# A change to a kernel

A Trainium2 kernel in Tile. Each change is traced through the code before it is run; then its result is given, and at the end why.

## The inputs

From the reference program:

~~~python
kernel_name = 'mk_gnn_preln_d1_gnn_r8_8262ed'
_drawn_inputs = setup_inputs
def setup_inputs(seed: int=0):
    np.random.seed(seed)
    _w = jnp.asarray
    def _rec_inputs():
        import jax
        import jax.numpy as jnp
        _gk = jax.random.key(seed)
        x = -0.0002117 + 1 * jax.random.normal(jax.random.fold_in(_gk, 1), (6250, 512), jnp.float32)
        src = jax.random.randint(jax.random.fold_in(_gk, 2), (100000,), 0, 6250, jnp.int32)
        dst = jax.random.randint(jax.random.fold_in(_gk, 3), (100000,), 0, 6250, jnp.int32)
        _o = jnp.argsort(dst, stable=True)
        src = src[_o]
        dst = dst[_o]
        return (x, src, dst)
    x, src, dst = _rec_inputs()
    def _L0_gnn_setup():
        import jax, jax.numpy as jnp
        import numpy as np
        N = 6250
        E = 20000
        D = 512
        H = 512
        NEG_SLOPE = 0.01
        def _cheb_norm(src, dst, n):
            deg = jax.ops.segment_sum(jnp.ones((src.shape[0],), jnp.float32), src, num_segments=n)
            dinv = jnp.where(deg > 0, jax.lax.rsqrt(jnp.maximum(deg, 1.0)), 0.0)
            return -dinv[src] * dinv[dst]
        def _cheb_conv(x, src, dst, norm, W0, W1, b):
            def prop(h):
                return jax.ops.segment_sum(h[src] * norm[:, None], dst, num_segments=x.shape[0])
            out = x @ W0
            tx1 = prop(x)
            out = out + tx1 @ W1
            return out + b
        def _layer_norm(x, gamma, beta, eps=1e-05):
            mu = jnp.mean(x, axis=-1, keepdims=True)
            var = jnp.mean(jnp.square(x - mu), axis=-1, keepdims=True)
            return (x - mu) * jax.lax.rsqrt(var + eps) * gamma + beta
        key = jax.random.key(seed)
        ks = jax.random.split(key, 8)
        s_in = 1.0 / np.sqrt(D)
        s_h = 1.0 / np.sqrt(H)
        x = jax.random.normal(ks[0], (N, D), jnp.float32)
        edge_index = jax.random.randint(ks[1], (2, E), 0, N, dtype=jnp.int64)
        return {'x': x, 'W1_0': jax.random.normal(ks[2], (D, H), jnp.float32) * s_in, 'W1_1': jax.random.normal(ks[3], (D, H), jnp.float32) * s_in, 'b1': jnp.zeros((H,), jnp.float32), 'gamma': jnp.ones((H,), jnp.float32), 'beta': jnp.zeros((H,), jnp.float32), 'W2_0': jax.random.normal(ks[4], (H, H), jnp.float32) * s_h, 'W2_1': jax.random.normal(ks[5], (H, H), jnp.float32) * s_h, 'b2': jnp.zeros((H,), jnp.float32), 'edge_index': edge_index}
    _L0_gnn_all = _L0_gnn_setup()
    _L0_gnn_in = {k: v for k, v in _L0_gnn_all.items() if k in ('W1_0', 'W1_1', 'b1', 'gamma', 'beta', 'W2_0', 'W2_1', 'b2')}
    del _L0_gnn_all
    return {'x': x, 'src': src, 'dst': dst, 'L0_gnn_W1_0': _L0_gnn_in['W1_0'], 'L0_gnn_W1_1': _L0_gnn_in['W1_1'], 'L0_gnn_b1': _L0_gnn_in['b1'], 'L0_gnn_gamma': _L0_gnn_in['gamma'], 'L0_gnn_beta': _L0_gnn_in['beta'], 'L0_gnn_W2_0': _L0_gnn_in['W2_0'], 'L0_gnn_W2_1': _L0_gnn_in['W2_1'], 'L0_gnn_b2': _L0_gnn_in['b2']}
def setup_inputs(seed=0):
    import zlib
    import numpy as np
    out = dict(_drawn_inputs(seed))
    spreads = {'L0_gnn_b1': (0.0, 0.1),
     'L0_gnn_gamma': (1.0, 0.2),
     'L0_gnn_beta': (0.0, 0.1),
     'L0_gnn_b2': (0.0, 0.1)}
    factors = {}
    for name, (base, spread) in spreads.items():
        noise = np.random.default_rng([zlib.crc32(name.encode()), seed]).standard_normal(out[name].shape)
        drawn = base * np.exp(spread * noise) if base else spread * noise
        out[name] = jnp.asarray(drawn.astype(out[name].dtype))
    for name, factor in factors.items():
        out[name] = (out[name] * factor).astype(out[name].dtype)
    return out
~~~

## The kernel

This version passes the check below.

~~~python
import math
from contextlib import ExitStack
import concourse.bass as bass
import concourse.tile as tile
from concourse import mybir
from concourse._compat import with_exitstack
F32 = mybir.dt.float32
BF = mybir.dt.bfloat16
I32 = mybir.dt.int32
AF = mybir.ActivationFunctionType
OP = mybir.AluOpType
AX = mybir.AxisListType
DVE = mybir.EngineType.DVE
PE = mybir.EngineType.PE
POOL = mybir.EngineType.Pool
P = 128
EPS = 1e-5
SLOPE = 0.01
NO_NODE = 16384
LOADED = 8
Q = 32
NQ = P // Q
SPREAD = 3.2
def parts(r):
    return [(lo, hi) for lo, hi in ((0, r - r % 16), (r - r % 16, r)) if lo < hi]
def chunk_ranges(N, E):
    NC = -(-E // P)
    res = []
    for b in range(-(-N // P)):
        ends = [min(N, b * P + q * Q) for q in range(NQ + 1)]
        m = max(math.ceil(SPREAD * math.sqrt(E * (n / N) * (1 - n / N)) / P) for n in ends)
        res.append([(max(0, ends[q] * E // (N * P) - m),
                     min(NC, -(-ends[q + 1] * E // (N * P)) + m)) for q in range(NQ)])
    return res
@with_exitstack
def gnn_kernel(
    ctx: ExitStack,
    tc: tile.TileContext,
    x: bass.AP,
    src: bass.AP,
    dst: bass.AP,
    W1_0: bass.AP,
    W1_1: bass.AP,
    b1: bass.AP,
    gamma: bass.AP,
    beta: bass.AP,
    W2_0: bass.AP,
    W2_1: bass.AP,
    b2: bass.AP,
    out: bass.AP,
):
    nc = tc.nc
    N, D = x.shape
    E = src.shape[0]
    NB = -(-N // P)
    EP = 125
    EJ = E // EP
    assert EP * EJ == E and D % P == 0 and NB <= P and N < NO_NODE
    KD = D // P
    NC = -(-E // P)
    NG = -(-NC // P)
    TAIL = E % P
    ranges = chunk_ranges(N, E)
    NK = max(hi - lo for r in ranges for lo, hi in r)
    rows = [min(P, N - i * P) for i in range(NB)]
    const = ctx.enter_context(tc.tile_pool(name="const", bufs=1))
    dram = ctx.enter_context(tc.tile_pool(name="dram", bufs=1, space=bass.MemoryType.DRAM))
    def dup(ap, n):
        return bass.AP(tensor=ap.tensor, offset=ap.offset, ap=[[0, n], [1, ap.shape[0]]])
    tab = [dram.tile([NB * P, D], F32, name=f"tab{i}") for i in range(2)]
    h_tab = dram.tile([NB * P, D], F32, name="h_tab")
    ident = const.tile([P, P], F32, name="ident")
    iota_r = const.tile([P, P], F32, name="iota_r")
    ones = const.tile([P, P], F32, name="ones")
    eps = const.tile([P, 1], F32, name="eps")
    dinv = const.tile([P, NB], F32, name="dinv")
    ndinv = const.tile([P, NB], F32, name="ndinv")
    sdinv = const.tile([P, NB], F32, name="sdinv")
    rs_all = const.tile([P, NB], F32, name="rs_all")
    nb_all = const.tile([P, NB], F32, name="nb_all")
    bias1 = const.tile([P, D], F32, name="bias1")
    bias2 = const.tile([P, D], F32, name="bias2")
    gam = const.tile([P, D], F32, name="gam")
    bet = const.tile([P, D], F32, name="bet")
    sidx = const.tile([P, NG * P], I32, name="sidx")
    n_seen = const.tile([P, NQ * NB], F32, name="n_seen")
    w_sb = [const.tile([P, KD, D], F32, name=f"w{i}") for i in range(4)]
    diff = const.tile([P, P], F32, name="diff")
    dl_ps = ctx.enter_context(tc.tile_pool(name="dl_ps", bufs=1, space=bass.MemoryType.PSUM))
    dl = dl_ps.tile([P, NG * P], F32, name="dl")
    edges = ctx.enter_context(ExitStack())
    ep = edges.enter_context(tc.tile_pool(name="edges", bufs=1))
    src_i = ep.tile([EP, EJ], I32, name="src_i")
    nc.sync.dma_start(src_i, src.rearrange("(p j) -> p j", j=EJ))
    FG = NC // P - (E % (P * P) == 0)
    chunks = []
    for ids, fill, name in ((dst, NO_NODE, "dst_c"), (src, 0, "src_c")):
        t = ep.tile([P, NG, P], I32, name=name)
        nc.vector.memset(t[:, FG:, :], fill)
        nc.sync.dma_start(t[:, :FG, :], ids[: FG * P * P].rearrange("(g c e) -> c g e", c=P, e=P))
        whole = E // P - FG * P
        if whole:
            nc.sync.dma_start(t[:whole, FG, :],
                              ids[FG * P * P : (E // P) * P].rearrange("(c e) -> c e", e=P))
        if TAIL:
            nc.sync.dma_start(t[whole : whole + 1, FG, :TAIL],
                              ids[E - TAIL :].rearrange("(c e) -> c e", c=1))
        chunks.append(t)
    for t, w in zip(w_sb, (W1_1, W1_0, W2_1, W2_0)):
        nc.scalar.dma_start(t, w.rearrange("(k p) d -> p k d", p=P))
    for t, v in ((bias1, b1), (bias2, b2), (gam, gamma), (bet, beta)):
        nc.scalar.dma_start(t, dup(v, P))
    nc.gpsimd.iota(diff, pattern=[[1, P]], base=0, channel_multiplier=-1,
                   allow_small_or_imprecise_dtypes=True)
    nc.gpsimd.iota(iota_r, pattern=[[1, P]], base=0, channel_multiplier=0,
                   allow_small_or_imprecise_dtypes=True)
    nc.vector.tensor_single_scalar(ident, diff, 0.0, op=OP.is_equal)
    nc.vector.memset(ones, 1.0)
    nc.vector.memset(eps, EPS)
    nc.vector.memset(n_seen, 0.0)
    with tc.tile_pool(name="turn", bufs=1) as wp, tc.tile_pool(
        name="turn_ps", bufs=2, space=bass.MemoryType.PSUM
    ) as wps:
        for t, res in zip(chunks, (dl, sidx)):
            f = wp.tile([P, NG, P], F32, name="f", bufs=2)
            nc.vector.tensor_copy(f, t)
            for g in range(NG):
                if res is dl:
                    nc.tensor.transpose(dl[:, g * P : (g + 1) * P], f[:, g, :], ident)
                else:
                    fT = wps.tile([P, P], F32, name="fT")
                    nc.tensor.transpose(fT, f[:, g, :], ident)
                    nc.scalar.activation(sidx[:, g * P : (g + 1) * P], fT, AF.Copy)
    GJ = 16
    assert EJ % GJ == 0
    with tc.tile_pool(name="deg", bufs=1) as dp, tc.tile_pool(name="onehot", bufs=3) as ohp, tc.tile_pool(
        name="deg_ps", bufs=1, space=bass.MemoryType.PSUM
    ) as dps:
        iota_g = dp.tile([P, P, GJ], BF, name="iota_g")
        nc.gpsimd.iota(iota_g, pattern=[[1, P], [0, GJ]], base=0, channel_multiplier=0,
                       allow_small_or_imprecise_dtypes=True)
        half_i = dp.tile([EP, EJ], I32, name="half_i")
        s_lo = dp.tile([EP, EJ], BF, name="s_lo")
        s_hi = dp.tile([EP, EJ], BF, name="s_hi")
        nc.vector.tensor_single_scalar(half_i, src_i, P - 1, op=OP.bitwise_and)
        nc.vector.tensor_copy(s_lo, half_i)
        half_i2 = dp.tile([EP, EJ], I32, name="half_i2")
        nc.vector.tensor_single_scalar(half_i2, src_i, 7, op=OP.arith_shift_right)
        nc.vector.tensor_copy(s_hi, half_i2)
        deg = dps.tile([P, NB], F32, name="deg")
        for g in range(EJ // GJ):
            cols = slice(g * GJ, (g + 1) * GJ)
            lo = ohp.tile([EP, P, GJ], BF, name="lo")
            hi = ohp.tile([EP, NB, GJ], BF, name="hi")
            nc.vector.tensor_tensor(lo, s_lo[:, None, cols].to_broadcast([EP, P, GJ]),
                                    iota_g[:EP], op=OP.is_equal)
            nc.vector.tensor_tensor(hi, s_hi[:, None, cols].to_broadcast([EP, NB, GJ]),
                                    iota_g[:EP, :NB, :], op=OP.is_equal)
            for j in range(GJ):
                nc.tensor.matmul(deg, lo[:, :, j], hi[:, :, j], start=(g == 0 and j == 0),
                                 stop=(g == EJ // GJ - 1 and j == GJ - 1))
        root = dp.tile([P, NB], F32, name="root")
        some = dp.tile([P, NB], F32, name="some")
        nc.vector.tensor_scalar_max(root, deg, 1.0)
        nc.vector.tensor_single_scalar(some, deg, 0.0, op=OP.is_gt)
        nc.scalar.activation(root, root, AF.Sqrt)
        nc.vector.reciprocal(root, root)
        nc.vector.tensor_mul(dinv, root, some)
        nc.vector.tensor_scalar_mul(ndinv, dinv, -1.0)
        nc.vector.tensor_scalar_mul(sdinv, dinv, SLOPE)
    GB = 4
    with tc.tile_pool(name="t0", bufs=3) as pool:
        for i0 in range(0, NB, GB):
            g = [i for i in range(i0, min(NB, i0 + GB))]
            n = len(g)
            xt = pool.tile([P, GB, D], F32, name="xg")
            full = sum(rows[i] == P for i in g)
            if full:
                nc.sync.dma_start(xt[:, :full, :],
                                  x[i0 * P : (i0 + full) * P, :].rearrange("(i p) d -> p i d", p=P))
            if full < n:
                nc.vector.memset(xt[:, full:, :], 0.0)
                for lo, hi in parts(rows[g[-1]]):
                    nc.sync.dma_start(xt[lo:hi, full, :], x[g[-1] * P + lo : g[-1] * P + hi, :])
            st = pool.tile([P, GB, 6], F32, name="st")
            mv = pool.tile([P, GB, 2], F32, name="mv")
            for j in range(n):
                nc.vector.bn_stats(st[:, j, :], xt[:, j, :])
                nc.vector.bn_aggr(mv[:, j, :], st[:, j, :])
            sd = pool.tile([P, GB], F32, name="sd")
            nc.scalar.activation(sd[:, :n], mv[:, :n, 1], AF.Sqrt, bias=eps)
            rs = rs_all[:, i0 : i0 + n]
            nb = nb_all[:, i0 : i0 + n]
            nc.vector.reciprocal(rs, sd[:, :n])
            nc.vector.scalar_tensor_tensor(nb, mv[:, :n, 0], -1.0, rs, op0=OP.mult, op1=OP.mult)
            sc = pool.tile([P, 2, GB], F32, name="sc")
            nc.vector.tensor_mul(sc[:, 0, :n], rs, dinv[:, i0 : i0 + n])
            nc.vector.tensor_mul(sc[:, 1, :n], nb, dinv[:, i0 : i0 + n])
            t0 = pool.tile([P, GB, D], F32, name="t0")
            for j in range(n):
                nc.scalar.activation(t0[:, j, :], xt[:, j, :], AF.Relu, bias=sc[:, 1, j : j + 1],
                                     scale=sc[:, 0, j : j + 1])
            nc.sync.dma_start(tab[0][i0 * P : (i0 + n) * P, :].rearrange("(i p) d -> p i d", p=P),
                              t0[:, :n, :])
    edges.close()
    unseen = const.tile([1, 1], I32, name="unseen")
    usual_path(tc, locals())
    n_unseen = nc.values_load(unseen[0:1, 0:1], min_val=0, max_val=E,
                              skip_runtime_bounds_check_because="a count of edges")
    with tc.If(n_unseen > 0):
        general_path(tc, x, src, dst, bias1, bias2, gam, bet, w_sb, dinv, ndinv, ident, iota_r,
                     ones, eps, diff, out)
def usual_path(tc, have):
    nc = tc.nc
    (x, out, rows, tab, h_tab, sidx, dl, iota_r, w_sb, ident, eps, ones, dinv, ndinv, sdinv, rs_all, nb_all,
     bias1, bias2, gam, bet, n_seen, unseen, ranges, NK, N, E, D, NB, NC, KD) = (
        have[n] for n in ("x out rows tab h_tab sidx dl iota_r w_sb ident eps ones dinv ndinv sdinv rs_all "
                          "nb_all bias1 bias2 gam bet n_seen unseen ranges NK N E D NB NC KD").split())
    R = 44
    with ExitStack() as es:
        ring = es.enter_context(tc.tile_pool(name="ring", bufs=1))
        pool = es.enter_context(tc.tile_pool(name="main", bufs=2))
        psum = es.enter_context(tc.tile_pool(name="main_ps", bufs=2, space=bass.MemoryType.PSUM))
        zr = [ring.tile([P, D], F32, name=f"zr{i}") for i in range(R)]
        es.enter_context(tc.manual_schedule(engines={PE, POOL}))
        seen = 0
        def gather(layer, t):
            nc.gpsimd.indirect_dma_start(
                out=zr[t % R], out_offset=None, in_=tab[layer],
                in_offset=bass.IndirectOffsetOnAxis(ap=sidx[:, t : t + 1], axis=0))
        def transposed(h, tag):
            ps = psum.tile([P, KD, P], F32, name=f"{tag}_ps", bufs=1)
            for kc in range(KD):
                nc.tensor.transpose(ps[:, kc, :], h[:, kc * P : (kc + 1) * P], ident)
            hT = pool.tile([P, KD, P], F32, name=tag)
            return ps, hT
        def own(layer, b):
            r = rows[b]
            xt = pool.tile([P, D], F32, name="xt")
            if r < P:
                nc.vector.memset(xt, 0.0)
            for lo, hi in parts(r):
                nc.sync.dma_start(xt[lo:hi], x[b * P + lo : b * P + hi, :])
            h = pool.tile([P, D], F32, name="h")
            if layer == 0:
                nc.scalar.activation(h, xt, AF.Relu, bias=nb_all[:, b : b + 1], scale=rs_all[:, b : b + 1])
            else:
                nc.sync.dma_start(h, h_tab[b * P : (b + 1) * P, :])
            ps, hT = transposed(h, "hT")
            nc.scalar.activation(hT, ps, AF.Copy)
            if layer == 1 and b == NB - 1:
                nc.vector.tensor_add(xt, xt, bias2)
            return xt, hT
        def start_products(u_ps, hT, w0, kcs):
            for kc in kcs:
                nc.tensor.matmul(u_ps, hT[:, kc, :], w0[:, kc, :], start=(kc == 0), stop=False)
        def sums(layer, b):
            nonlocal seen
            rng = ranges[b]
            sel = pool.tile([P, NQ, NK, Q], F32, name="sel")
            node = pool.tile([P, NQ, Q], F32, name="node")
            nc.scalar.activation(node, iota_r.rearrange("p (q c) -> p q c", c=Q), AF.Copy, bias=float(b * P))
            n = rng[0][1] - rng[0][0]
            step = rng[1][0] - rng[0][0]
            if all(rng[q] == (rng[0][0] + q * step, rng[0][1] + q * step) for q in range(NQ)):
                dl0 = dl[:, rng[0][0] : rng[0][0] + 1]
                parts = [(sel[:, :, :n, :], node[:, :, None, :].to_broadcast([P, NQ, n, Q]),
                          bass.AP(tensor=dl0.tensor, offset=dl0.offset,
                                  ap=[dl0.ap[0], [step, NQ], [1, n], [0, Q]]))]
            else:
                parts = [(sel[:, q, : hi - lo, :], node[:, q, None, :].to_broadcast([P, hi - lo, Q]),
                          dl[:, lo:hi, None].to_broadcast([P, hi - lo, Q]))
                         for q, (lo, hi) in enumerate(rng)]
            for o, i, d in parts:
                nc.vector.tensor_tensor(o, d, i, op=OP.is_equal)
                if layer == 0:
                    held = pool.tile([P, NQ, NK, Q], BF, name="held")
                    nc.scalar.activation(held[:, : o.shape[1], : o.shape[2]] if len(o.shape) == 4
                                         else held[:, 0, : o.shape[1], :], o, AF.Copy,
                                         accum_out=n_seen[:, seen : seen + 1])
                    seen += 1
            ps = psum.tile([P, D], F32, name="ps")
            for s in range(NK):
                for q, (lo, hi) in enumerate(rng):
                    if lo + s < hi:
                        nc.tensor.matmul(ps[q * Q : (q + 1) * Q, :], sel[:, q, s, :], zr[(lo + s) % R],
                                         start=(s == 0), stop=(lo + s == hi - 1))
            agg = pool.tile([P, D], F32, name="agg")
            nc.scalar.activation(agg, ps, AF.Copy, scale=ndinv[:, b : b + 1])
            return agg
        def finish(layer, b, v, xt):
            if layer == 1:
                o = pool.tile([P, D], F32, name="o")
                if b < NB - 1:
                    nc.vector.tensor_add(v, v, bias2)
                nc.vector.tensor_add(o, v, xt)
                for lo, hi in parts(rows[b]):
                    nc.sync.dma_start(out[b * P + lo : b * P + hi, :], o[lo:hi])
                return
            nc.vector.tensor_add(v, v, bias1)
            st = pool.tile([P, 6], F32, name="st")
            mv = pool.tile([P, 2], F32, name="mv")
            nc.vector.bn_stats(st, v)
            nc.vector.bn_aggr(mv, st)
            sd = pool.tile([P, 1], F32, name="sd")
            nc.scalar.activation(sd, mv[:, 1:2], AF.Sqrt, bias=eps)
            rs = pool.tile([P, 1], F32, name="rs")
            nc.vector.scalar_tensor_tensor(v, v, mv[:, 0:1], gam, op0=OP.subtract, op1=OP.mult)
            nc.vector.reciprocal(rs, sd)
            nc.vector.scalar_tensor_tensor(v, v, rs, bet, op0=OP.mult, op1=OP.add)
            di = dinv[:, b : b + 1]
            t = pool.tile([P, D], F32, name="t")
            nc.scalar.activation(t, v, AF.Copy, scale=sdinv[:, b : b + 1])
            nc.vector.scalar_tensor_tensor(t, v, di, t, op0=OP.mult, op1=OP.max)
            nc.sync.dma_start(tab[1][b * P : (b + 1) * P, :], t)
            g = pool.tile([P, D], F32, name="g")
            nc.scalar.activation(g, v, AF.Copy, scale=SLOPE)
            nc.vector.tensor_tensor(g, v, g, op=OP.max)
            nc.sync.dma_start(h_tab[b * P : (b + 1) * P, :], g)
        for layer in range(2):
            w0, w1 = w_sb[2 * layer + 1], w_sb[2 * layer]
            t = 0
            for b in range(NB):
                ahead = ranges[b][0][0] + R
                assert max(hi for _, hi in ranges[b]) <= ahead
                while t < min(NC, ahead):
                    gather(layer, t)
                    t += 1
                if b == 0:
                    xt, hT = own(layer, 0)
                    u_ps = psum.tile([P, D], F32, name="u_ps")
                    start_products(u_ps, hT, w0, range(KD))
                if b + 1 < NB:
                    next_xt, hT = own(layer, b + 1)
                agg = sums(layer, b)
                if b + 1 < NB:
                    next_ps = psum.tile([P, D], F32, name="u_ps")
                    start_products(next_ps, hT, w0, range(KD // 2))
                aT_ps, aT = transposed(agg, "aT")
                nc.vector.tensor_copy(aT, aT_ps)
                if b + 1 < NB:
                    start_products(next_ps, hT, w0, range(KD // 2, KD))
                for kc in range(KD):
                    nc.tensor.matmul(u_ps, aT[:, kc, :], w1[:, kc, :], start=False, stop=(kc == KD - 1))
                finish(layer, b, u_ps, xt)
                xt, u_ps = next_xt, next_ps
            if layer == 0:
                total = pool.tile([P, 1], F32, name="total")
                nc.vector.tensor_reduce(total, n_seen, AX.X, OP.add)
                all_ps = psum.tile([P, KD, P], F32, name="aT_ps", bufs=1)
                nc.tensor.matmul(all_ps[0:1, 0, 0:1], total, ones[:, 0:1], start=True, stop=True)
                nc.vector.tensor_scalar(unseen, all_ps[0:1, 0, 0:1], -1.0, float(E), op0=OP.mult, op1=OP.add)
def general_path(tc, x, src, dst, bias1, bias2, gam, bet, w_sb, dinv, ndinv, ident, iota_r, ones, eps,
                 diff, out):
    ctx = ExitStack()
    nc = tc.nc
    N, D = x.shape
    E = src.shape[0]
    NB = -(-N // P)
    NC = -(-E // P)
    EP = 125
    EJ = E // EP
    KD = D // P
    NS = NC + NB - 1
    NG = -(-NS // P)
    TAIL = NC * P - E
    rows = [min(P, N - i * P) for i in range(NB)]
    const = ctx.enter_context(tc.tile_pool(name="g_const", bufs=1))
    dram = ctx.enter_context(tc.tile_pool(name="g_dram", bufs=1, space=bass.MemoryType.DRAM))
    z_tab = [dram.tile([N, D], F32, name=f"z_tab{i}") for i in range(2)]
    e_src = dram.tile([NC, P], I32, name="e_src")
    e_dst = dram.tile([NC, P], I32, name="e_dst")
    acc = const.tile([P, NB * D], F32, name="acc")
    dl = const.tile([P, NG * P], F32, name="dl_g")
    sidx = const.tile([P, NG * P], I32, name="sidx_g")
    brow = const.tile([1, NG * P], I32, name="brow")
    nc.vector.memset(acc[:, (NB - 1) * D :], 0.0)
    edges = ExitStack()
    ep = edges.enter_context(tc.tile_pool(name="g_edges", bufs=1))
    src_i = ep.tile([EP, EJ], I32, name="src_g")
    dst_i = ep.tile([EP, EJ], I32, name="dst_g")
    half_i = ep.tile([EP, EJ], I32, name="half_g")
    nc.sync.dma_start(src_i, src.rearrange("(p j) -> p j", j=EJ))
    nc.sync.dma_start(dst_i, dst.rearrange("(p j) -> p j", j=EJ))
    next_i = ep.tile([EP, 1], I32, name="next_i")
    nc.sync.dma_start(next_i[: EP - 1], dst[EJ:].rearrange("(p j) -> p j", j=EJ)[:, 0:1])
    dst_f = ep.tile([EP, EJ + 1], F32, name="dst_f")
    nc.vector.memset(dst_f[:, EJ:], float(NO_NODE))
    nc.vector.tensor_copy(dst_f[:, :EJ], dst_i)
    nc.vector.tensor_copy(dst_f[: EP - 1, EJ:], next_i[: EP - 1])
    counts = ep.tile([EP, NB + 2], F32, name="counts")
    scr = ep.tile([EP, EJ], F32, name="scr")
    nc.vector.memset(counts[:, 0:1], 0.0)
    nc.vector.memset(counts[:, NB : NB + 1], float(EJ))
    for b in range(1, NB):
        nc.vector.tensor_scalar(scr, dst_f[:, :EJ], float(b * P), None, op0=OP.is_lt, op1=OP.add,
                                accum_out=counts[:, b : b + 1])
    nc.vector.tensor_tensor(scr, dst_f[:, :EJ], dst_f[:, 1:], op=OP.is_gt)
    nc.vector.tensor_reduce(counts[:, NB + 1 :], scr, AX.X, OP.add)
    off = ep.tile([P, NB + 2], F32, name="off")
    cidx = ep.tile([P, NG], I32, name="cidx")
    b_lo = ep.tile([P, NG], F32, name="b_lo")
    unsorted = ep.tile([1, 1], I32, name="unsorted")
    with tc.tile_pool(name="step_ps", bufs=1, space=bass.MemoryType.PSUM) as sps:
        off_ps = sps.tile([P, NB + 2], F32, name="off_ps")
        nc.tensor.matmul(off_ps, ones[:EP, :], counts, start=True, stop=True)
        nc.vector.tensor_copy(off, off_ps)
        nc.vector.tensor_copy(unsorted, off[0:1, NB + 1 :])
        at = ep.tile([P, 2, NB], F32, name="at")
        at_i = ep.tile([P, 2, NB], I32, name="at_i")
        nc.vector.tensor_copy(at[:, 0, :], off[:, :NB])
        nc.vector.tensor_scalar_add(at[:, 1, :], off[:, 1 : NB + 1], -1.0)
        nc.vector.tensor_copy(at_i, at)
        at_s = ep.tile([P, 2, NB], I32, name="at_s")
        nc.vector.tensor_single_scalar(at_s, at_i, 7, op=OP.arith_shift_right)
        row = ep.tile([P, 2, NB], F32, name="row")
        nc.vector.tensor_copy(row, at_s)
        full = ep.tile([P, NB], F32, name="full")
        nc.vector.tensor_tensor(full, off[:, 1 : NB + 1], off[:, :NB], op=OP.is_gt)
        n_st = ep.tile([P, NB], F32, name="n_st")
        nc.vector.tensor_sub(n_st, row[:, 1, :], row[:, 0, :])
        nc.vector.scalar_tensor_tensor(n_st, n_st, 1.0, full, op0=OP.add, op1=OP.mult)
        ends = ep.tile([P, NB], F32, name="ends0")
        nc.vector.tensor_copy(ends, n_st)
        k = 1
        while k < NB:
            more = ep.tile([P, NB], F32, name=f"ends{k}")
            nc.vector.tensor_copy(more[:, :k], ends[:, :k])
            nc.vector.tensor_add(more[:, k:], ends[:, k:], ends[:, : NB - k])
            ends, k = more, 2 * k
        shift = ep.tile([P, NB], F32, name="shift")
        nc.vector.tensor_sub(shift, row[:, 0, :], ends)
        nc.vector.tensor_add(shift, shift, n_st)
        t_id = ep.tile([P, NG], F32, name="t_id")
        nc.gpsimd.iota(t_id, pattern=[[P, NG]], base=0, channel_multiplier=1,
                       allow_small_or_imprecise_dtypes=True)
        cmp = ep.tile([P, NG, NB], F32, name="cmp")
        wide = [P, NG, NB]
        nc.vector.tensor_tensor(cmp, ends[:, None, :].to_broadcast(wide),
                                t_id[:, :, None].to_broadcast(wide), op=OP.is_le)
        b_of = ep.tile([P, NG], F32, name="b_of")
        nc.vector.tensor_reduce(b_of, cmp, AX.X, OP.add)
        nc.vector.tensor_scalar_mul(b_lo, b_of, float(P))
        nc.vector.tensor_tensor(cmp, iota_r[:, None, :NB].to_broadcast(wide),
                                b_of[:, :, None].to_broadcast(wide), op=OP.is_equal)
        nc.vector.tensor_mul(cmp, cmp, shift[:, None, :].to_broadcast(wide))
        c_of = ep.tile([P, NG], F32, name="c_of")
        nc.vector.tensor_reduce(c_of, cmp, AX.X, OP.add)
        nc.vector.tensor_add(c_of, c_of, t_id)
        nc.vector.tensor_scalar_min(cidx, c_of, float(NC - 1))
        nc.vector.tensor_scalar_min(b_of, b_of, float(NB - 1))
        for g in range(NG):
            b_ps = sps.tile([1, P], F32, name="b_ps", bufs=2)
            nc.tensor.matmul(b_ps, b_of[:, g : g + 1], ident, start=True, stop=True)
            nc.vector.tensor_copy(brow[:, g * P : (g + 1) * P], b_ps)
    nc.sync.dma_start(e_src.rearrange("c e -> (c e)")[:E].rearrange("(p j) -> p j", j=EJ), src_i)
    nc.sync.dma_start(e_dst.rearrange("c e -> (c e)")[:E].rearrange("(p j) -> p j", j=EJ), dst_i)
    if TAIL:
        tail = ep.tile([1, 2, TAIL], I32, name="tail")
        nc.vector.memset(tail[:, 0, :], 0)
        nc.vector.memset(tail[:, 1, :], NO_NODE)
        nc.sync.dma_start(e_src[NC - 1 : NC, P - TAIL :], tail[:, 0, :])
        nc.sync.dma_start(e_dst[NC - 1 : NC, P - TAIL :], tail[:, 1, :])
    def layer_norm_stats(pool, v, r):
        st = pool.tile([P, 6], F32, name="st")
        mv = pool.tile([P, 2], F32, name="mv")
        nc.vector.bn_stats(st[:r], v)
        nc.vector.bn_aggr(mv[:r], st[:r])
        sd = pool.tile([P, 1], F32, name="sd")
        nc.scalar.activation(sd[:r], mv[:r, 1:2], AF.Sqrt, bias=eps[:r])
        rs = pool.tile([P, 1], F32, name="rs")
        nc.vector.reciprocal(rs[:r], sd[:r])
        return mv, rs
    def products(pool, psum, h, r, i, wz, wu, table, add):
        hT_ps = psum.tile([P, KD, P], F32, name="hT_ps")
        for kc in range(KD):
            nc.tensor.transpose(hT_ps[:, kc, :r], h[:r, kc * P : (kc + 1) * P], ident[:r, :r])
        hT = pool.tile([P, KD, P], F32, name="hT")
        nc.scalar.activation(hT[:, :, :r], hT_ps[:, :, :r], AF.Copy)
        z_ps = psum.tile([P, D], F32, name="z_ps")
        u_ps = psum.tile([P, D], F32, name="u_ps")
        for ps, w in ((z_ps, wz), (u_ps, wu)):
            for kc in range(KD):
                nc.tensor.matmul(ps[:r], hT[:, kc, :r], w[:, kc, :], start=(kc == 0), stop=(kc == KD - 1))
        z = pool.tile([P, D], F32, name="z")
        nc.scalar.activation(z[:r], z_ps[:r], AF.Copy, scale=dinv[:r, i : i + 1])
        nc.sync.dma_start(table[i * P : i * P + r, :], z[:r])
        nc.vector.tensor_add(acc[:r, i * D : (i + 1) * D], u_ps[:r], add)
    with tc.tile_pool(name="l1", bufs=2) as pool, tc.tile_pool(
        name="l1_ps", bufs=2, space=bass.MemoryType.PSUM
    ) as psum:
        for i, r in enumerate(rows):
            xt = pool.tile([P, D], F32, name="xt")
            nc.sync.dma_start(xt[:r], x[i * P : i * P + r, :])
            mv, rs = layer_norm_stats(pool, xt[:r], r)
            nb = pool.tile([P, 1], F32, name="nb")
            nc.vector.scalar_tensor_tensor(nb[:r], mv[:r, 0:1], -1.0, rs[:r], op0=OP.mult, op1=OP.mult)
            h = pool.tile([P, D], F32, name="h")
            nc.scalar.activation(h[:r], xt[:r], AF.Relu, bias=nb[:r], scale=rs[:r])
            products(pool, psum, h, r, i, w_sb[0], w_sb[1], z_tab[0], bias1[:r])
    n_off = nc.values_load(unsorted[0:1, 0:1], min_val=0, max_val=E,
                           skip_runtime_bounds_check_because="a count of edges")
    with tc.tile_pool(name="group", bufs=1) as gp, tc.tile_pool(
        name="group_ps", bufs=1, space=bass.MemoryType.PSUM
    ) as gps:
        with tc.If(n_off > 0):
            hi_f = gp.tile([EP, EJ], F32, name="hi_f")
            before = gp.tile([P, P], F32, name="before")
            place = gp.tile([P, NB], F32, name="place")
            nc.vector.tensor_single_scalar(half_i, dst_i, 7, op=OP.arith_shift_right)
            nc.vector.tensor_copy(hi_f, half_i)
            nc.vector.tensor_single_scalar(before, diff, 0.0, op=OP.is_gt)
            nc.vector.tensor_copy(place, off[:, :NB])
            with tc.For_i(0, EJ) as j:
                oh = gp.tile([EP, NB], F32, name="oh")
                nc.vector.tensor_tensor(oh, hi_f[:, bass.ds(j, 1)].to_broadcast([EP, NB]),
                                        iota_r[:EP, :NB], op=OP.is_equal)
                rank = gps.tile([P, NB], F32, name="rank")
                total = gps.tile([P, NB], F32, name="total")
                nc.tensor.matmul(rank, before[:EP, :], oh, start=True, stop=True)
                nc.tensor.matmul(total, ones[:EP, :], oh, start=True, stop=True)
                to = gp.tile([EP, NB], F32, name="to")
                nc.vector.tensor_add(to, rank[:EP], place[:EP])
                nc.vector.tensor_mul(to, to, oh)
                pos = gp.tile([EP, 1], F32, name="pos")
                nc.vector.tensor_reduce(pos, to, AX.X, OP.add)
                pos_i = gp.tile([EP, 1], I32, name="pos_i")
                nc.vector.tensor_copy(pos_i, pos)
                nc.vector.tensor_add(place, place, total)
                for tab, vals, name in ((e_src, src_i, "vs"), (e_dst, dst_i, "vd")):
                    v = gp.tile([EP, 1], I32, name=name)
                    nc.vector.tensor_copy(v, vals[:, bass.ds(j, 1)])
                    nc.gpsimd.indirect_dma_start(
                        out=tab.rearrange("c (e o) -> (c e) o", o=1),
                        out_offset=bass.IndirectOffsetOnAxis(ap=pos_i[:, :1], axis=0),
                        in_=v, in_offset=None)
    with tc.tile_pool(name="rows", bufs=3) as rp, tc.tile_pool(
        name="rows_ps", bufs=2, space=bass.MemoryType.PSUM
    ) as rps:
        for g in range(NG):
            cols = slice(g * P, (g + 1) * P)
            for tab, res in ((e_src, sidx), (e_dst, dl)):
                e_r = rp.tile([P, P], I32, name="e_r")
                nc.gpsimd.indirect_dma_start(
                    out=e_r, out_offset=None, in_=tab,
                    in_offset=bass.IndirectOffsetOnAxis(ap=cidx[:, g : g + 1], axis=0))
                e_f = rp.tile([P, P], F32, name="e_f")
                if res is dl:
                    nc.vector.tensor_scalar(e_f, e_r, b_lo[:, g : g + 1], None, op0=OP.subtract)
                else:
                    nc.vector.tensor_copy(e_f, e_r)
                eT = rps.tile([P, P], F32, name="eT")
                nc.tensor.transpose(eT, e_f, ident)
                nc.vector.tensor_copy(res[:, cols], eT)
    edges.close()
    def propagate(table, tag):
        with tc.tile_pool(name=f"p{tag}", bufs=4) as pool, tc.tile_pool(
            name=f"p{tag}_ps", bufs=4, space=bass.MemoryType.PSUM
        ) as psum:
            blocks = ()
            for t in range(NS):
                if t % LOADED == 0:
                    n = min(LOADED, NS - t)
                    _, blocks = nc.values_load_multi_w_load_instructions(
                        brow[0:1, t : t + n], engines=(DVE,), min_val=0, max_val=NB - 1,
                        skip_runtime_bounds_check_because="held to the last block above")
                b = blocks[t % LOADED]
                zr = pool.tile([P, D], F32, name="zr", bufs=12)
                nc.gpsimd.indirect_dma_start(
                    out=zr, out_offset=None, in_=table,
                    in_offset=bass.IndirectOffsetOnAxis(ap=sidx[:, t : t + 1], axis=0))
                sel = pool.tile([P, P], F32, name="sel")
                nc.vector.tensor_scalar(sel, iota_r, dl[:, t : t + 1], None, op0=OP.is_equal)
                ps = psum.tile([P, D], F32, name="ps")
                nc.tensor.matmul(ps, sel, zr, start=True, stop=True)
                block = acc[:, bass.ds(b * D, D)]
                nc.vector.scalar_tensor_tensor(block, ps, ndinv[:, bass.ds(b, 1)], block,
                                               op0=OP.mult, op1=OP.add)
    propagate(z_tab[0], 1)
    with tc.tile_pool(name="l2", bufs=3) as pool, tc.tile_pool(
        name="l2_ps", bufs=2, space=bass.MemoryType.PSUM
    ) as psum:
        for i, r in enumerate(rows):
            xt = pool.tile([P, D], F32, name="xt")
            nc.sync.dma_start(xt[:r], x[i * P : i * P + r, :])
            xb = pool.tile([P, D], F32, name="xb")
            nc.gpsimd.tensor_add(xb[:r], xt[:r], bias2[:r])
            v = acc[:r, i * D : (i + 1) * D]
            mv, rs = layer_norm_stats(pool, v, r)
            h = pool.tile([P, D], F32, name="h")
            nc.vector.scalar_tensor_tensor(h[:r], v, mv[:r, 0:1], gam[:r], op0=OP.subtract, op1=OP.mult)
            nc.vector.scalar_tensor_tensor(h[:r], h[:r], rs[:r], bet[:r], op0=OP.mult, op1=OP.add)
            nc.vector.scalar_tensor_tensor(h[:r], h[:r], SLOPE, h[:r], op0=OP.mult, op1=OP.max)
            products(pool, psum, h, r, i, w_sb[2], w_sb[3], z_tab[1], xb[:r])
    propagate(z_tab[1], 2)
    full_b = N // P
    STORE = 8
    for i in range(0, full_b, STORE):
        n = min(STORE, full_b - i)
        nc.sync.dma_start(
            out[i * P : (i + n) * P, :].rearrange("(i p) d -> p i d", p=P),
            acc[:, i * D : (i + n) * D].rearrange("p (i d) -> p i d", d=D))
    if full_b < NB:
        nc.sync.dma_start(out[full_b * P :, :], acc[: N - full_b * P, full_b * D :])
    ctx.close()
_INS = ['x', 'src', 'dst', 'L0_gnn_W1_0', 'L0_gnn_W1_1', 'L0_gnn_b1', 'L0_gnn_gamma', 'L0_gnn_beta',
        'L0_gnn_W2_0', 'L0_gnn_W2_1', 'L0_gnn_b2']
_OUTS = [((6250, 512), 'float32')]
def kernel(**inputs):
    import numpy as _np
    import concourse.bacc as _bacc
    import concourse.tile as _tile
    from concourse import mybir as _mybir
    from concourse.bass_utils import run_bass_kernel_spmd as _run
    nc = _bacc.Bacc("TRN2", target_bir_lowering=False, num_devices=1)
    arrays, args = {}, []
    for name in _INS:
        a = _np.ascontiguousarray(inputs[name])
        arrays[f"in_{name}_dram"] = a
        args.append(nc.dram_tensor(f"in_{name}_dram", a.shape, _mybir.dt.from_np(a.dtype), kind="ExternalInput").ap())
    for i, (shape, dtype) in enumerate(_OUTS):
        dt = _mybir.dt.from_np(_np.dtype(dtype))
        args.append(nc.dram_tensor(f"out_{i}_dram", shape, dt, kind="ExternalOutput").ap())
    with _tile.TileContext(nc) as tc:
        gnn_kernel(tc, *args)
    r = _run(nc, [arrays], core_ids=[0])
    got = tuple(r.results[0][f"out_{i}_dram"] for i in range(len(_OUTS)))
    return got[0]
~~~

## The check

Each version is built for the chip and then run in the instruction-level simulator with its race detector on. The run must end, and the outputs must be finite and agree with the reference within bounds. A version can fail by a data race, a semaphore race, a deadlock, NaN or inf, wrong values, a read of memory that it has not written, or a refusal by the build. The simulator fills memory that was never written with NaN and refuses most reads of bytes that still belong to an earlier tile. Tile gives a tile its slot at its first write; tiles of one tag take their slots in the order in which the code first writes them, while other ready work may be reordered; a deadlock over slots is found when the kernel is built. The race detector takes semaphore waits and drains, with what follows from them, as order. Queue order serves between TensorE's matmuls and transposes, except in the row-tile case below; on another engine it does not order a compute instruction's write after an earlier compute instruction's read, whatever the distance. It also counts as data races, when nothing orders them, two engines on one PSUM bank and 32-partition quadrant, reads included; two matmuls from different row tiles of one tiling mode into one bank and quadrant; and two Pool instructions in which different Q7 cores both read or both write the same 16 partitions, the cores being counted from each operand's start partition. A wait on an engine's compute instruction covers its earlier compute instructions. Most reads of SBUF or PSUM bytes last written under another tensor's name are refused, padding included.

## Change 1, to the kernel above

~~~diff
--- before.py
+++ after.py
@@ -92,11 +92,30 @@
     ep = edges.enter_context(tc.tile_pool(name="edges", bufs=1))
     src_i = ep.tile([EP, EJ], I32, name="src_i")
     nc.sync.dma_start(src_i, src.rearrange("(p j) -> p j", j=EJ))
+    groups, i = [], 0
+    while i < NB:
+        n = min(NB - i, 2 if not groups else 5 if len(groups) == 1 else 7)
+        groups.append((i, n))
+        i += n
+    xp = edges.enter_context(tc.tile_pool(name="xs", bufs=1))
+    xs = []
+    for i0, n in groups:
+        t = xp.tile([P, n, D], F32, name=f"xs{i0}")
+        full = sum(r == P for r in rows[i0 : i0 + n])
+        if full < n:
+            nc.gpsimd.memset(t[:, full:, :], 0.0)
+        if full:
+            nc.sync.dma_start(t[:, :full, :],
+                              x[i0 * P : (i0 + full) * P, :].rearrange("(i p) d -> p i d", p=P))
+        for lo, hi in parts(rows[i0 + n - 1]) if full < n else ():
+            at = (i0 + full) * P
+            nc.sync.dma_start(t[lo:hi, full, :], x[at + lo : at + hi, :])
+        xs.append(t)
     FG = NC // P - (E % (P * P) == 0)
     chunks = []
     for ids, fill, name in ((dst, NO_NODE, "dst_c"), (src, 0, "src_c")):
         t = ep.tile([P, NG, P], I32, name=name)
-        nc.vector.memset(t[:, FG:, :], fill)
+        nc.gpsimd.memset(t[:, FG:, :], fill)
         nc.sync.dma_start(t[:, :FG, :], ids[: FG * P * P].rearrange("(g c e) -> c g e", c=P, e=P))
         whole = E // P - FG * P
         if whole:
@@ -107,17 +126,100 @@
                               ids[E - TAIL :].rearrange("(c e) -> c e", c=1))
         chunks.append(t)
     for t, w in zip(w_sb, (W1_1, W1_0, W2_1, W2_0)):
-        nc.scalar.dma_start(t, w.rearrange("(k p) d -> p k d", p=P))
+        nc.sync.dma_start(t, w.rearrange("(k p) d -> p k d", p=P))
     for t, v in ((bias1, b1), (bias2, b2), (gam, gamma), (bet, beta)):
-        nc.scalar.dma_start(t, dup(v, P))
+        nc.sync.dma_start(t, dup(v, P))
+    LO = P // 2
+    HI = 2 * NB
+    GJ = 20
+    assert EJ % (2 * GJ) == 0
+    iota_g = ep.tile([P, HI, GJ], BF, name="iota_g")
+    nc.gpsimd.iota(iota_g, pattern=[[1, HI], [0, GJ]], base=0, channel_multiplier=0,
+                   allow_small_or_imprecise_dtypes=True)
     nc.gpsimd.iota(diff, pattern=[[1, P]], base=0, channel_multiplier=-1,
                    allow_small_or_imprecise_dtypes=True)
     nc.gpsimd.iota(iota_r, pattern=[[1, P]], base=0, channel_multiplier=0,
                    allow_small_or_imprecise_dtypes=True)
+    nc.gpsimd.memset(eps, EPS)
+    nc.gpsimd.memset(ones, 1.0)
+    nc.gpsimd.memset(n_seen, 0.0)
+    both = ep.tile([P, 2 * HI], F32, name="both")
+    with tc.tile_pool(name="deg", bufs=1) as dp, tc.tile_pool(name="onehot", bufs=2) as ohp, tc.tile_pool(
+        name="deg_ps", bufs=1, space=bass.MemoryType.PSUM
+    ) as dps:
+        s_lo = dp.tile([EP, EJ], BF, name="s_lo")
+        s_hi = dp.tile([EP, EJ], BF, name="s_hi")
+        half_i = dp.tile([EP, EJ], I32, name="half_i")
+        nc.vector.tensor_single_scalar(half_i, src_i, LO - 1, op=OP.bitwise_and)
+        nc.vector.tensor_copy(s_lo, half_i)
+        half_i2 = dp.tile([EP, EJ], I32, name="half_i2")
+        nc.vector.tensor_single_scalar(half_i2, src_i, 6, op=OP.arith_shift_right)
+        nc.vector.tensor_copy(s_hi, half_i2)
+        both_ps = dps.tile([P, 2 * HI], F32, name="both_ps")
+        for g in range(EJ // (2 * GJ)):
+            hot = []
+            for s, n, name in ((s_lo, LO, "lo"), (s_hi, HI, "hi")):
+                t = ohp.tile([EP, 2, n, GJ], BF, name=name)
+                nc.vector.tensor_tensor(
+                    t, s[:, g * 2 * GJ : (g + 1) * 2 * GJ].rearrange("p (s j) -> p s j", s=2)[:, :, None, :]
+                    .to_broadcast([EP, 2, n, GJ]),
+                    iota_g[:EP, None, :n, :].to_broadcast([EP, 2, n, GJ]), op=OP.is_equal)
+                hot.append(t.rearrange("p s n j -> p (s n) j"))
+            for j in range(GJ):
+                nc.tensor.matmul(both_ps, hot[0][:, :, j], hot[1][:, :, j], start=(g == 0 and j == 0),
+                                 stop=(g == EJ // (2 * GJ) - 1 and j == GJ - 1))
+        nc.vector.tensor_copy(both, both_ps)
+    nm_all = ep.tile([P, NB], F32, name="nm_all")
+    sq_all = ep.tile([P, NB], F32, name="sq_all")
+    with tc.tile_pool(name="stats", bufs=2) as sp:
+        sums = sp.tile([P, NB], F32, name="sums", bufs=1)
+        for (i0, n), t in zip(groups, xs):
+            for j in range(n):
+                junk = sp.tile([P, D], BF, name="junk")
+                nc.scalar.activation(junk, t[:, j, :], AF.Copy, accum_out=sums[:, i0 + j : i0 + j + 1])
+            nc.scalar.activation(nm_all[:, i0 : i0 + n], sums[:, i0 : i0 + n], AF.Copy, scale=-1.0 / D)
+            for j in range(n):
+                junk = sp.tile([P, D], BF, name="junk")
+                nc.scalar.activation(junk, t[:, j, :], AF.Square, bias=nm_all[:, i0 + j : i0 + j + 1],
+                                     accum_out=sq_all[:, i0 + j : i0 + j + 1])
+        nc.scalar.activation(rs_all, sq_all, AF.Sqrt, bias=eps, scale=1.0 / D)
+        nc.vector.reciprocal(rs_all, rs_all)
+        nc.vector.tensor_mul(nb_all, nm_all, rs_all)
     nc.vector.tensor_single_scalar(ident, diff, 0.0, op=OP.is_equal)
-    nc.vector.memset(ones, 1.0)
-    nc.vector.memset(eps, EPS)
-    nc.vector.memset(n_seen, 0.0)
+    with tc.tile_pool(name="fold", bufs=1) as dp, tc.tile_pool(
+        name="fold_ps", bufs=1, space=bass.MemoryType.PSUM
+    ) as dps:
+        turned = dp.tile([P, P], F32, name="turned")
+        nc.vector.tensor_copy(turned[:, :LO], ident[:, LO:])
+        nc.vector.tensor_copy(turned[:, LO:], ident[:, :LO])
+        deg = dps.tile([P, NB], F32, name="deg")
+        halves = both.rearrange("p (s b t) -> p s t b", s=2, t=2)
+        for i, (k, s, t, m) in enumerate(((slice(0, LO), 0, 0, ident), (slice(LO, P), 1, 0, turned),
+                                          (slice(0, LO), 0, 1, turned), (slice(LO, P), 1, 1, ident))):
+            nc.tensor.matmul(deg, m[k, :], halves[k, s, t, :], start=(i == 0), stop=(i == 3))
+        root = dp.tile([P, NB], F32, name="root")
+        some = dp.tile([P, NB], F32, name="some")
+        nc.vector.tensor_scalar_max(root, deg, 1.0)
+        nc.scalar.activation(root, root, AF.Sqrt)
+        nc.vector.tensor_single_scalar(some, deg, 0.0, op=OP.is_gt)
+        nc.vector.reciprocal(root, root)
+        nc.vector.tensor_mul(dinv, root, some)
+        nc.vector.tensor_scalar_mul(ndinv, dinv, -1.0)
+        nc.vector.tensor_scalar_mul(sdinv, dinv, SLOPE)
+        sc = dp.tile([P, 2, NB], F32, name="sc")
+        nc.vector.tensor_mul(sc[:, 0, :], rs_all, dinv)
+        nc.vector.tensor_mul(sc[:, 1, :], nb_all, dinv)
+        for (i0, n), t in zip(groups, xs):
+            for j in range(n):
+                i = i0 + j
+                if i % 2:
+                    nc.vector.tensor_scalar(t[:, j, :], t[:, j, :], sc[:, 0, i : i + 1], sc[:, 1, i : i + 1],
+                                            op0=OP.mult, op1=OP.add)
+                    nc.vector.tensor_scalar_max(t[:, j, :], t[:, j, :], 0.0)
+                else:
+                    nc.scalar.activation(t[:, j, :], t[:, j, :], AF.Relu, bias=sc[:, 1, i : i + 1],
+                                         scale=sc[:, 0, i : i + 1])
+            nc.sync.dma_start(tab[0][i0 * P : (i0 + n) * P, :].rearrange("(i p) d -> p i d", p=P), t)
     with tc.tile_pool(name="turn", bufs=1) as wp, tc.tile_pool(
         name="turn_ps", bufs=2, space=bass.MemoryType.PSUM
     ) as wps:
@@ -131,77 +233,6 @@
                     fT = wps.tile([P, P], F32, name="fT")
                     nc.tensor.transpose(fT, f[:, g, :], ident)
                     nc.scalar.activation(sidx[:, g * P : (g + 1) * P], fT, AF.Copy)
-    GJ = 16
-    assert EJ % GJ == 0
-    with tc.tile_pool(name="deg", bufs=1) as dp, tc.tile_pool(name="onehot", bufs=3) as ohp, tc.tile_pool(
-        name="deg_ps", bufs=1, space=bass.MemoryType.PSUM
-    ) as dps:
-        iota_g = dp.tile([P, P, GJ], BF, name="iota_g")
-        nc.gpsimd.iota(iota_g, pattern=[[1, P], [0, GJ]], base=0, channel_multiplier=0,
-                       allow_small_or_imprecise_dtypes=True)
-        half_i = dp.tile([EP, EJ], I32, name="half_i")
-        s_lo = dp.tile([EP, EJ], BF, name="s_lo")
-        s_hi = dp.tile([EP, EJ], BF, name="s_hi")
-        nc.vector.tensor_single_scalar(half_i, src_i, P - 1, op=OP.bitwise_and)
-        nc.vector.tensor_copy(s_lo, half_i)
-        half_i2 = dp.tile([EP, EJ], I32, name="half_i2")
-        nc.vector.tensor_single_scalar(half_i2, src_i, 7, op=OP.arith_shift_right)
-        nc.vector.tensor_copy(s_hi, half_i2)
-        deg = dps.tile([P, NB], F32, name="deg")
-        for g in range(EJ // GJ):
-            cols = slice(g * GJ, (g + 1) * GJ)
-            lo = ohp.tile([EP, P, GJ], BF, name="lo")
-            hi = ohp.tile([EP, NB, GJ], BF, name="hi")
-            nc.vector.tensor_tensor(lo, s_lo[:, None, cols].to_broadcast([EP, P, GJ]),
-                                    iota_g[:EP], op=OP.is_equal)
-            nc.vector.tensor_tensor(hi, s_hi[:, None, cols].to_broadcast([EP, NB, GJ]),
-                                    iota_g[:EP, :NB, :], op=OP.is_equal)
-            for j in range(GJ):
-                nc.tensor.matmul(deg, lo[:, :, j], hi[:, :, j], start=(g == 0 and j == 0),
-                                 stop=(g == EJ // GJ - 1 and j == GJ - 1))
-        root = dp.tile([P, NB], F32, name="root")
-        some = dp.tile([P, NB], F32, name="some")
-        nc.vector.tensor_scalar_max(root, deg, 1.0)
-        nc.vector.tensor_single_scalar(some, deg, 0.0, op=OP.is_gt)
-        nc.scalar.activation(root, root, AF.Sqrt)
-        nc.vector.reciprocal(root, root)
-        nc.vector.tensor_mul(dinv, root, some)
-        nc.vector.tensor_scalar_mul(ndinv, dinv, -1.0)
-        nc.vector.tensor_scalar_mul(sdinv, dinv, SLOPE)
-    GB = 4
-    with tc.tile_pool(name="t0", bufs=3) as pool:
-        for i0 in range(0, NB, GB):
-            g = [i for i in range(i0, min(NB, i0 + GB))]
-            n = len(g)
-            xt = pool.tile([P, GB, D], F32, name="xg")
-            full = sum(rows[i] == P for i in g)
-            if full:
-                nc.sync.dma_start(xt[:, :full, :],
-                                  x[i0 * P : (i0 + full) * P, :].rearrange("(i p) d -> p i d", p=P))
-            if full < n:
-                nc.vector.memset(xt[:, full:, :], 0.0)
-                for lo, hi in parts(rows[g[-1]]):
-                    nc.sync.dma_start(xt[lo:hi, full, :], x[g[-1] * P + lo : g[-1] * P + hi, :])
-            st = pool.tile([P, GB, 6], F32, name="st")
-            mv = pool.tile([P, GB, 2], F32, name="mv")
-            for j in range(n):
-                nc.vector.bn_stats(st[:, j, :], xt[:, j, :])
-                nc.vector.bn_aggr(mv[:, j, :], st[:, j, :])
-            sd = pool.tile([P, GB], F32, name="sd")
-            nc.scalar.activation(sd[:, :n], mv[:, :n, 1], AF.Sqrt, bias=eps)
-            rs = rs_all[:, i0 : i0 + n]
-            nb = nb_all[:, i0 : i0 + n]
-            nc.vector.reciprocal(rs, sd[:, :n])
-            nc.vector.scalar_tensor_tensor(nb, mv[:, :n, 0], -1.0, rs, op0=OP.mult, op1=OP.mult)
-            sc = pool.tile([P, 2, GB], F32, name="sc")
-            nc.vector.tensor_mul(sc[:, 0, :n], rs, dinv[:, i0 : i0 + n])
-            nc.vector.tensor_mul(sc[:, 1, :n], nb, dinv[:, i0 : i0 + n])
-            t0 = pool.tile([P, GB, D], F32, name="t0")
-            for j in range(n):
-                nc.scalar.activation(t0[:, j, :], xt[:, j, :], AF.Relu, bias=sc[:, 1, j : j + 1],
-                                     scale=sc[:, 0, j : j + 1])
-            nc.sync.dma_start(tab[0][i0 * P : (i0 + n) * P, :].rearrange("(i p) d -> p i d", p=P),
-                              t0[:, :n, :])
     edges.close()
     unseen = const.tile([1, 1], I32, name="unseen")
     usual_path(tc, locals())
~~~

### Trace

1. Hunks in order.
- Hunk 1: all of `x` is loaded into SBUF pool `xs` (tiles `xs{i0}`, [128, n, 512] fp32); the `chunks` memset moves to GpSimd.
- Hunk 2: weight and bias DMAs move to the sync queue; `iota_g` becomes [128, 98, 20] bf16; three memsets move to GpSimd; new degree count into PSUM `both_ps` [128, 196], copied to `both`; statistics into `sums`, `nm_all`, `sq_all`, `rs_all`, `nb_all`; four fold matmuls into PSUM `deg` [128, 49]; in-place ReLU on `xs`, stored to `tab[0]`.
- Hunk 3: the old degree block and the `t0` block go. All their waits were made by Tile.

2. Constants. NB = 49, last rows = 6250 − 6144 = 106, EJ = 800, NC = 782, NG = 7, FG = 6, LO = 64, HI = 98. 800 % 40 = 0, so 20 trips of `g`.

3. Groups: (0,2), (2,5), (7,7), (14,7), (21,7), (28,7), (35,7), (42,7); the sum is 49. For (42,7), full = 6. `nc.gpsimd.memset(t[:, full:, :], 0.0)` fills block 48, then `parts(106)` gives (0,96) and (96,106) at row 6144. Every byte of every `xs` tile has a writer, and Tile orders the DMAs after the overlapping memset.

4. Does SBUF hold it? Bytes per partition.
- `const`: ident, iota_r, ones, diff 2048; four bias rows 8192; `w_sb` 32768; `sidx` 3584; small tiles about 2000. About 48,600.
- `edges`: src_i 3200, chunks 7168, iota_g 3920, both 784, nm/sq about 450. About 15,500.
- `xs`: 49 × 2048 = 100,352.
- Base about 164,500.
- Degree phase: `deg` pool 1600 + 1600 + 3200 + 3200 = 9600; `onehot` 2 × (5120 + 7840) = 25,920. Peak about 200,000.
The Trainium skill, "SBUF — State Buffer", gives about 208 KiB usable (212,992 bytes). The margin is about 12 KiB. The `stats`, `fold` and `turn` pools are smaller and open after those close. It fits.

5. PSUM space. `dl` is 896 × 4 = 3584 bytes, two banks. `both_ps` is 784 bytes, one bank. `deg` is one bank. No shortage.

6. Degree count. src ≤ 6249, so `src >> 6` ≤ 97 < 98 and `src & 63` < 64, all exact in bf16. `hot[0]` is [125, 128, 20] with row index s·64 + lo; `hot[1]` is [125, 196, 20] with index s·98 + hi. At g = 0, j = 0 the columns used are 0 and 20; at g = 19, j = 19 they are 779 and 799. Every edge is counted once in the diagonal blocks (s, s). All 400 matmuls have K = 125 from partition 0, one row tile, `start` only on the first. The broadcasts have three free dims after the partition dim, as `sel` operands do, and `iota_g` is written whole before use. Two slots per tag are released after 20 matmuls each; no cycle forms.

7. Fold arithmetic. Column index s·98 + 2b + t matches `(s b t)`. Node = 128b + 64t + lo. `turned[k, c]` is 1 at c = k − 64 for k ≥ 64 and at c = k + 64 for k < 64.
- i = 0: `ident[0:64]`, s = 0, t = 0, rows 0–63.
- i = 1: `turned[64:128]`, s = 1, t = 0, rows 0–63.
- i = 2: `turned[0:64]`, s = 0, t = 1, rows 64–127.
- i = 3: `ident[64:128]`, s = 1, t = 1, rows 64–127.
All four write 128 partitions × 49 columns; the off-diagonal blocks are not read. The values are right if the four run in order.

8. Are the four fold matmuls ordered? The line is `nc.tensor.matmul(deg, m[k, :], halves[k, s, t, :], start=(i == 0), stop=(i == 3))`. K = 64, and `k` alternates between `slice(0, LO)` and `slice(LO, P)`. The Trainium skill, "TensorE: Matmul & The Clock Gate", states that the row tile follows the start partition of the operands, and that matmuls in distinct row groups run concurrently. So i = 0 and 2 use row tile 0, i = 1 and 3 use row tile 64, all in one 64×128 tiling mode. All four write the one bank of `deg`, in all four quadrants. The Trainium skill, "PSUM — Partial Sum Buffer", states that different row tiles may not access one bank at once and that software must synchronise them.

9. Does anything separate i = 0 from i = 1? Tile gives two TensorE instructions queue order only, and the check says queue order does not serve across row tiles. Matmul 0 waits on VectorE for `both` and `ident`. Matmul 1 waits on VectorE for `turned[:, :LO]` and `turned[:, LO:]`; those copies read only `ident`, so they do not follow matmul 0. No drain, no reader of `deg` and no second PSUM tile stands between the four lines. The pair (0,1) is unordered, and so are (1,2) and (2,3). This is the conflict the check names, and it is there on every schedule.

10. Readers of `deg`. `tensor_scalar_max(root, deg, 1.0)` and `tensor_single_scalar(some, deg, ...)` are both VectorE reads after the last matmul. The ScalarE `Sqrt` touches only SBUF `root`. No second engine on that bank.

11. Statistics. For each block `accum_out` writes one column of `sums`; `nm_all` = −sum/512; `Square` with bias −mean gives the centred sum of squares. `rs_all` = 1/sqrt(var + eps), `nb_all` = −mean · rs, as before. The bf16 `junk` takes only the discarded output, since the accumulator adds fp32 results. Padded rows of block 48 give rs = 1/sqrt(1e-5), finite. All 49 columns are written before the whole-tile `Sqrt`. `junk` is rewritten on ScalarE through two slots, write after write, with Tile's release between them.

12. In-place ReLU. Odd blocks: (x · sc0) + sc1, then max with 0, on VectorE with two fp32 pointer scalars. Even blocks on ScalarE. The writes depend on `sc`, which follows `rs_all` and so every statistics read of `xs`. The store of the last group covers rows 5376–6271 of the 6272 in `tab[0]`.

13. GpSimd memsets and iotas all start at partition 0, so each core keeps its own 16 partitions, and they write different tiles. SBUF targets only. `ident` is still written before the `turn` transposes.

14. Weighing. Space, indices and values close. The build is expected to accept the fold, since operands starting at partition 0 or 64 are legal tile positions; a builder refusal is a smaller possibility. The one fault is that of steps 8 and 9: matmuls from row tiles 0 and 64 into the bank of `deg` with queue order alone. The forecast is a data race reported at the second fold matmul.

Verdict before the run: it fails with a data race (chance of passing: 12 in 100).

### Result

The version failed with a data race.

~~~text
PsumBankConflict: PSUM bank conflict (core 0): PE WRITE(deg_866) and the earlier PE WRITE(deg_866) both use PSUM bank 2, partitions 0-31, and nothing orders them: the earlier instruction is PE instruction #801 and engine PE is only synchronized with PE instructions through #800. PSUM collision: two Tensor Engine matmuls from different row tiles (stationary operands at SBUF partitions 0 and 64, tiling mode 64x128) write the same PSUM bank quadrant (partitions 0-127 and 0-127) without ordering. The PE array runs different row tiles of one tiling mode concurrently; on trn2 this is NRT error 1004 (PSUM_COLLISION) at 4 or more fp32 columns per matmul and silently wrong sums at 1-2 columns.
Prior Instruction I-867 :  PE Matmult wait:S[DVE_49]>=46 out=[dt.float32@deg_866_set:[[49, 128], [1, 49]]] in=[dt.float32@both_139_set:[[196, 64], [2, 49]], dt.float32@ident_63_set:[[128, 64], [1, 128]]] start_tensor_calc=True stop_tensor_calc=False tile_size=(64, 128) tile_position=(0, 0) 
Current Instruction I-868 :  PE Matmult wait:S[DVE_49]>=48 out=[dt.float32@deg_866_set:[[49, 128], [1, 49]]] in=[dt.float32@both_139_set+12642:[[196, 64], [2, 49]], dt.float32@turned_863_set+8192:[[128, 64], [1, 128]]] start_tensor_calc=False stop_tensor_calc=False tile_size=(64, 128) tile_position=(64, 0) 
~~~

## Trying a fix

Steps 8 and 9 found this fault: I-867 is fold matmul i = 0, at tile_position (0, 0), and I-868 is i = 1, at (64, 0). Both write `deg_866` in PSUM bank 2; PE instruction #801 lies beyond the synchronized #800. A repair must give each row tile its own bank.

~~~diff
--- before.py
+++ after.py
@@ -193,9 +193,12 @@
         nc.vector.tensor_copy(turned[:, :LO], ident[:, LO:])
         nc.vector.tensor_copy(turned[:, LO:], ident[:, :LO])
-        deg = dps.tile([P, NB], F32, name="deg")
+        deg_ps = [dps.tile([P, NB], F32, name=f"deg_ps{s}") for s in range(2)]
         halves = both.rearrange("p (s b t) -> p s t b", s=2, t=2)
         for i, (k, s, t, m) in enumerate(((slice(0, LO), 0, 0, ident), (slice(LO, P), 1, 0, turned),
                                           (slice(0, LO), 0, 1, turned), (slice(LO, P), 1, 1, ident))):
-            nc.tensor.matmul(deg, m[k, :], halves[k, s, t, :], start=(i == 0), stop=(i == 3))
+            nc.tensor.matmul(deg_ps[s], m[k, :], halves[k, s, t, :], start=(i < 2), stop=(i >= 2))
+        deg = dp.tile([P, NB], F32, name="deg")
+        nc.vector.tensor_copy(deg, deg_ps[0])
+        nc.vector.tensor_add(deg, deg, deg_ps[1])
         root = dp.tile([P, NB], F32, name="root")
         some = dp.tile([P, NB], F32, name="some")
~~~

Matmuls 0 and 2 now share one bank from row tile 0, matmuls 1 and 3 another from row tile 64, so queue order serves inside each. Each VectorE instruction reads one PSUM operand, and the added counts are exact integers in fp32. PSUM then holds four banks with `dl`; SBUF gains 196 bytes per partition. The remaining risk is a second fault after instruction #801, in the in-place ReLU or in the reuse of the `xs` space, though the trace found none. Chance of passing: 87 in 100.

The patched version passed the check.

The pass confirms the forecast: no second fault showed, and the folded degrees gave right outputs; the patched version was not run on a chip. The patch cures the fault: each bank of `deg_ps` receives one row tile, and no order is added between the tiles. It gives up one PSUM bank and adds two VectorE instructions. "A repair must give each row tile its own bank" is too strong: a semaphore wait between matmuls from different row tiles, or K = 128 operands in one row tile, with zeros against the off-diagonal blocks, would also remove the conflict.

## Why change 1 failed

The rule that decides the case is in the Trainium skill, "PSUM — Partial Sum Buffer": different row tiles must not access one bank and quadrant at once, and software has to order them. One accumulation group is no exception. Before the change, every matmul into `deg` took its operands from partition 0 with K = 125, so one row tile wrote the bank and queue order served. A run on a chip is exposed to the same fault: that page reports error 1004 at four or more fp32 columns per matmul, and the fold matmuls write 49.

The trace in hindsight. The forecast of the trace was right. Steps 8 and 9 decided it: they named row tiles 0 and 64, the 64×128 tiling mode and the second fold matmul. The first run already settled the doubt of step 14 about a builder refusal, and that the tiles of steps 4 and 5 fit, since the version was built. The message does not name the unordered pairs (1,2) and (2,3) of step 9; the patched version separates those too, by bank. It keeps the four-matmul arithmetic of step 7, split into two groups that VectorE adds, and the statistics and in-place ReLU of steps 11 and 12 unchanged. The pass bears out their values.

To carry over. When a change slices the contraction dimension so that matmul operands start at different partitions (here 0 and 64), check whether those matmuls write the same PSUM bank and quadrant. Queue order does not separate different row tiles of one tiling mode that write one PSUM bank and quadrant, even within one accumulation group.
